# A change to a kernel

A Trainium2 kernel in raw Bass. Each change is traced through the code before it is run; then its result is given, and at the end why.

## The inputs

From the reference program:

~~~python
kernel_name = 'mk_seq_preln_d1_jaxref_r8_043018'
_drawn_inputs = setup_inputs
def setup_inputs(seed: int=0):
    np.random.seed(seed)
    _w = jnp.asarray
    def _L0_attn_setup():
        import jax, jax.numpy as jnp
        import numpy as np
        import math
        B, L, D, H = (32, 64, 512, 32)
        HD = D // H
        key = jax.random.key(seed)
        ks = jax.random.split(key, 9)
        s = 1.0 / math.sqrt(D)
        return {'x': jax.random.normal(ks[0], (B, L, D), jnp.float32), 'Wq': jax.random.normal(ks[1], (D, D), jnp.float32) * s, 'bq': jax.random.normal(ks[2], (D,), jnp.float32) * s, 'Wk': jax.random.normal(ks[3], (D, D), jnp.float32) * s, 'bk': jax.random.normal(ks[4], (D,), jnp.float32) * s, 'Wv': jax.random.normal(ks[5], (D, D), jnp.float32) * s, 'bv': jax.random.normal(ks[6], (D,), jnp.float32) * s, 'Wo': jax.random.normal(ks[7], (D, D), jnp.float32) * s, 'bo': jax.random.normal(ks[8], (D,), jnp.float32) * s}
    _L0_attn_in = _L0_attn_setup()
    def _L0_ffn_setup():
        import jax, jax.numpy as jnp
        import numpy as np
        B_, S, D = (4, 512, 512)
        E, R, O = (8, 16, 512)
        TOP_K = 2
        SCALING = 8.0 / R
        key = jax.random.key(seed)
        ks = jax.random.split(key, 5)
        x = jax.random.normal(ks[0], (B_, S, D), dtype=jnp.float32)
        router_w = jax.random.normal(ks[1], (E, D), dtype=jnp.float32) * (1.0 / np.sqrt(D))
        router_b = jax.random.normal(ks[2], (E,), dtype=jnp.float32) * 0.01
        A = jax.random.normal(ks[3], (E, R, D), dtype=jnp.float32) * (1.0 / np.sqrt(D))
        Bm = jax.random.normal(ks[4], (E, O, R), dtype=jnp.float32) * 0.02
        return {'x': x, 'router_w': router_w, 'router_b': router_b, 'A': A, 'Bm': Bm}
    _L0_ffn_in = _L0_ffn_setup()
    _d = {'L0_attn_x': _L0_attn_in['x'], 'L0_attn_Wq': _L0_attn_in['Wq'], 'L0_attn_bq': _L0_attn_in['bq'], 'L0_attn_Wk': _L0_attn_in['Wk'], 'L0_attn_bk': _L0_attn_in['bk'], 'L0_attn_Wv': _L0_attn_in['Wv'], 'L0_attn_bv': _L0_attn_in['bv'], 'L0_attn_Wo': _L0_attn_in['Wo'], 'L0_attn_bo': _L0_attn_in['bo'], 'L0_ffn_router_w': _L0_ffn_in['router_w'], 'L0_ffn_router_b': _L0_ffn_in['router_b'], 'L0_ffn_A': _L0_ffn_in['A'], 'L0_ffn_Bm': _L0_ffn_in['Bm']}
    _x0 = _d['L0_attn_x']
    _d['L0_attn_x'] = jax.random.normal(jax.random.fold_in(jax.random.key(seed), 1), (2, 1024, 512), dtype=_x0.dtype)
    del _x0
    return _d
def setup_inputs(seed=0):
    import zlib
    import numpy as np
    out = dict(_drawn_inputs(seed))
    spreads = {}
    factors = {'L0_attn_bq': 8.0, 'L0_attn_bk': 8.0, 'L0_ffn_router_b': 8.0}
    for name, (base, spread) in spreads.items():
        noise = np.random.default_rng([zlib.crc32(name.encode()), seed]).standard_normal(out[name].shape)
        drawn = base * np.exp(spread * noise) if base else spread * noise
        out[name] = jnp.asarray(drawn.astype(out[name].dtype))
    for name, factor in factors.items():
        out[name] = (out[name] * factor).astype(out[name].dtype)
    return out
~~~

## The kernel

This version passes the check below. Parts that the changes do not touch are left out, as marked.

~~~python
from contextlib import ExitStack
import concourse.bass as bass
from concourse import mybir
ALU = mybir.AluOpType
ACT = mybir.ActivationFunctionType
AX = mybir.AxisListType
F32 = mybir.dt.float32
BF16 = mybir.dt.bfloat16
P = 128
BATCH, L, D = 2, 1024, 512
H, HD = 32, 16
E, R, TOP = 8, 16, 2
# ... lines 13 to 16 left out
TT = L // P
KC = D // P
HG = 4
NG = H // HG
CH = 512
NCH = L // CH
TPC = CH // P
SLOT = P // HG
NEG = -1e30
LOW = -3e38
PARTS = 3
Q_PART = (0, 0, 0, 1, 1, 2)
K_PART = (0, 1, 2, 0, 1, 0)
TERMS = HD * len(Q_PART)
MROWS = 2
STEPS = [(c, kb, CH - P * max(0, kb - TPC * c)) for c in range(NCH) for kb in range(TPC * (c + 1))]
NS = len(STEPS)
# ... lines 34 to 36 left out
UNITS = []
# ... lines 38 to 42 left out
NU = len(UNITS)
DIAG_UNITS = [v for v in range(NU) if UNITS[v][4]]
PV_LAG = 2
NSPLIT = 2 * KC * NCH
STACK_DMAS = 2 * len(Q_PART)
BODY = 3
LOOPS = (NG - 2) // BODY
UNIT_STEPS = 9
EARLY = 9
def cut(units, steps):
    step_cost = [STEPS[s][2] + P for s in steps]
    unit_cost = [UNITS[v][3] + P for v in units]
    dealt, v = {}, 0
    for x, s in enumerate(steps):
        start = v
        while v < len(units) and sum(unit_cost[:v + 1]) * sum(step_cost) <= sum(unit_cost) * sum(step_cost[:x + 1]):
            v += 1
        dealt[s] = units[start:v]
    assert v == len(units)
    return dealt
DEALT = {**cut(range(EARLY, NU), range(UNIT_STEPS)), **cut(range(EARLY), range(UNIT_STEPS, NS))}
def units_of(s):
    return [("unit" if s < UNIT_STEPS else "early", v) for v in DEALT[s]]
# ... lines 66 to 102 stand in the diff
PROJ_BANK, PROJ_BANKS = 2, 4
ST_BANK = 2
NPROJ = NSPLIT + TT
LAPS = [len(range(r, NG, BODY)) for r in range(BODY)]
POOL_CONSTS = 9
VEC_CONSTS = 3 + E
FIRST_MAX, LAST_MAX = NSPLIT // KC + 5, NPROJ - 4
def head_items(u):
    if FIRST_MAX <= u <= LAST_MAX:
        n, k = LAST_MAX + 1 - FIRST_MAX, u - FIRST_MAX
        return [("unit", v) for v in range(NU * k // n, NU * (k + 1) // n)]
    if u == LAST_MAX + 1:
        return ["max rows"]
    n, k = NPROJ - 2 - LAST_MAX, u - LAST_MAX - 2
    return [("early", v) for v in range(EARLY * k // n, EARLY * (k + 1) // n)] if k >= 0 else []
def split_unit(u):
    return u // (2 * NCH), u % 2, u // 2 % NCH
def tiles_before(u):
    if u == 0:
        return range(0, TPC)
    return range(TPC + 2 * (u - 1), TPC + 2 * u) if u <= 2 else range(0)
def block_kernel(nc, x, wq, bq, wk, bk, wv, bv, wo, bo, rw, rb, la, lb, out):
    parts = nc.dram_tensor("qk_parts", [BATCH, 2, PARTS, D, L], BF16).ap()
    with ExitStack() as ctx:
        def sb(name, shape, dt=F32):
            return ctx.enter_context(nc.sbuf_tensor(name, shape, dt))
        def sem(name):
            return ctx.enter_context(nc.semaphore(name))
        ident = sb("ident", [P, P])
# ... lines 132 to 140 left out
        rb_row = sb("rb_row", [P, E])
        rank = sb("rank", [P, TT, E])
        x_in = sb("x_in", [P, XR, D])
        ln_stat = sb("ln_stat", [P, 2, 6])
        ln_mv = sb("ln_mv", [P, 2, 2])
        ln_var = sb("ln_var", [P, 2])
        ln_rstd = sb("ln_rstd", [P, 2])
        minus_half = sb("minus_half", [P, 1])
        xh = sb("xh", [P, 2, D])
        xhT = sb("xhT", [P, KC, L])
        att = xhT[:, :, :].rearrange("p a b -> p (a b)").rearrange("p (t d) -> p t d", t=TT)
        qf = sb("qf", [P, 2, CH])
        rest = sb("rest", [P, 2, CH])
        split = sb("split", [P, 2, PARTS, CH], BF16)
        v_sb = sb("v_sb", [P, TT, D])
        x2 = v_sb
        vg = sb("vg", [P, BODY, TT, HG, SLOT])
        qs = sb("qs", [P, BODY, HG, L], BF16)
        ks = sb("ks", [P, BODY, HG, L], BF16)
        mx = sb("mx", [P, NCH, HG * TT])
        mf = sb("mf", [P, HG * TT])
        mb = sb("mb", [P, P], BF16)
        mt = sb("mt", [P, P], BF16)
# ... lines 164 to 170 stand in the diff
        hw = pt_flat[:, 0:TT * ER].rearrange("p (t n) -> p t n", t=TT)
        hwT = sb("hwT", [P, 2, TPC, P])
        rt = sb("rt", [P, 7, TT, E])
        rs = sb("rs", [P, 8, TT])
        banks = ctx.enter_context(nc.psum_tensor("banks", [P, 8, CH], F32))
        O_BANK = 6
        LOGIT_BANK, H_BANK = 6, 2
        RING_BANKS = (0, 1, 7)
# ... lines 179 to 183 left out
        s_stack = [sem(f"stack_loaded{i}") for i in range(BODY)]
        s_mrow = sem("max_rows_loaded")
        s_y = sem("y_stored")
        s_pool = sem("pool_consts")
        s_vec = sem("vector_consts")
# ... lines 189 to 204 left out
        s_filled = sem("ring_bank_filled")
        s_emptied = sem("ring_bank_emptied")
        s_neg = sem("minus_one_rows_copied")
# ... lines 208 to 220 stand in the diff
        s_wo = sem("att_projected")
        s_x2 = sem("x2_ready")
        s_lg = sem("router_logits")
# ... lines 224 to 232 left out
        def group_loop(eng, b, group):
            group(b * NG, 0, 0, True, False)
            with eng.Fori(0, LOOPS) as k:
                for q in range(BODY):
# ... lines 237 to 241 left out
        def _(sp):
            with sp.Fori(0, BATCH) as b:
                parts_b = parts[bass.ds(b, 1)]
                x_b = x[bass.ds(b, 1)]
                for i in range(TT):
                    if i >= XR:
                        sp.wait_ge(s_xh, b * (2 * TT) + (i - XR + 1))
                    sp.dma_start(x_in[:, i % XR, :], x_b[0, i * P:(i + 1) * P, :]).then_inc(s_x[i % XR], 16)
                def store_parts(u):
                    t, w, c = split_unit(u)
                    sp.wait_ge(s_q1, b * NSPLIT + u + 1)
                    sp.wait_ge(s_q3, b * NSPLIT + u + 1)
                    dst = parts_b[0, w, :, t * P:(t + 1) * P, c * CH:(c + 1) * CH].rearrange("s d l -> d s l")
                    sp.dma_start(dst, split[:, u % 2, :, :]).then_inc(s_parts[u % 4], 16)
                def load_block(g, r, k):
                    w, n = k // len(Q_PART), k % len(Q_PART)
                    dst, part = ((qs, Q_PART[n]), (ks, K_PART[n]))[w]
                    src = parts_b[0, w, part, bass.ds(g * (HG * HD), HG * HD), :]
                    sp.dma_start(dst[n * HD:(n + 1) * HD, r, :, :],
                                 src.rearrange("(j d) l -> d j l", j=HG)).then_inc(s_stack[r], 16)
                def load_stack(g, r):
# ... lines 263 to 269 stand in the diff
                                     mt[m * HG * TT:(m + 1) * HG * TT, :]).then_inc(s_mrow, 16)
                per_unit = 4
                blocks = [(g, k) for g in range(BODY) for k in range(STACK_DMAS)]
                for u in range(NSPLIT):
# ... lines 274 to 276 left out
                    for g, k in blocks[(u - NSPLIT // KC) * per_unit:(u - NSPLIT // KC + 1) * per_unit]:
                        if k == 0:
                            t = g * KC // NG
                            for q in range(4):
                                sp.wait_ge(s_parts[q], b * (16 * NSPLIT // 4) + 16 * (t + 1))
                            sp.nop(nofuse=True)
                        load_block(g, g, k)
                for k in range(4):
                    sp.wait_ge(s_parts[k], b * (16 * NSPLIT // 4) + 16 * KC)
                sp.nop(nofuse=True)
# ... lines 287 to 293 stand in the diff
                for i in range(TT):
                    if i >= XR:
                        sp.wait_ge(s_x2, b * TT + (i - XR + 1))
                    sp.dma_start(x_in[:, i % XR, :], x_b[0, i * P:(i + 1) * P, :]).then_inc(s_x[i % XR], 16)
                sp.wait_ge(s_x2, b * TT + TT)
                sp.nop(nofuse=True)
            sp.wait_ge(s_y, BATCH * TT * 16 + 1)
        @block.gpsimd
        def _(pool):
            pool.memset(ident[:, :], 0.0).then_inc(s_pool, 1)
            pool.memset(ident_b[:, :], 0.0).then_inc(s_pool, 1)
            pool.memset(strip[:, :], 0.0).then_inc(s_pool, 1)
            pool.memset(vg[:, :, :, :, :], 0.0).then_inc(s_pool, 1)
            pool.memset(minus_half[:, :], -0.5).then_inc(s_pool, 1)
            pool.wait_ge(s_pool, 5)
            for m in (ident, ident_b):
                pool.affine_select(out=m[:, :], in_=m[:, :], compare_op=ALU.not_equal, fill=1.0, base=0,
                                   pattern=[[-1, P]], channel_multiplier=1).then_inc(s_pool, 1)
            pool.affine_select(out=strip[:, CH - P:], in_=strip[:, CH - P:], compare_op=ALU.is_ge, fill=NEG, base=0,
                               pattern=[[-1, P]], channel_multiplier=1).then_inc(s_pool, 1)
            pool.memset(vg[:, :, :, :, HD:HD + 1], 1.0).then_inc(s_pool, 1)
            pool.wait_ge(s_pool, POOL_CONSTS)
            pool.wait_ge(s_vec, VEC_CONSTS)
            for i in range(BODY):
                first = 1 if i == 0 else 0
                pool.dma_start(ks[TERMS:TERMS + MROWS, i, first:HG, :],
                               ks[TERMS:TERMS + MROWS, 0, 0, :].unsqueeze(1).to_broadcast([MROWS, HG - first, L])
                               ).then_inc(s_neg, 16)
            with pool.Fori(0, BATCH) as b:
                def copy_v(n, g, r):
                    pool.tensor_copy(vg[:, r, :, :, 0:HD],
                                     v_sb[:, :, bass.ds(g * (HG * HD), HG * HD)].rearrange("p t (j d) -> p t j d", j=HG)
                                     ).then_inc(s_vg, 1)
                def inverse_deviation(m):
                    pool.wait_ge(s_var, b * (2 * TT) + (m + 1))
                    pool.tensor_tensor(out=ln_rstd[:, m % 2:m % 2 + 1], in0=ln_var[:, m % 2:m % 2 + 1],
                                       in1=minus_half[:, :], op=ALU.pow).then_inc(s_rstd, 1)
                for i in range(TT):
                    inverse_deviation(i)
# ... lines 333 to 351 stand in the diff
                    pool.tensor_tensor(out=x_in[:, i % XR, :], in0=x_in[:, i % XR, :], in1=bo_row[:, :],
                                       op=ALU.add).then_inc(s_xb, 1)
                    if i:
# ... lines 355 to 357 left out
        def _(act):
# ... lines 359 to 369 left out
            for row, src in ((bv_row, bv), (bo_row, bo), (rb_row, rb)):
                n = src.shape[0]
                act.dma_start(row[:, :], src.rearrange("(a n) -> a n", a=1).to_broadcast([P, n])).then_inc(s_small, 16)
# ... lines 373 to 377 left out
            with act.Fori(0, BATCH) as b:
                def copy_transposed(i):
                    act.wait_ge(s_xT, b * (2 * TT) + (i + 1))
                    act.activation(xhT[:, :, i * P:(i + 1) * P], banks[:, i % 2, :].rearrange("p (k c) -> p k c", k=KC),
                                   ACT.Copy).then_inc(s_xTc, 1)
                act.wait_ge(s_bias, 2 * 16)
                act.activation(bias_q[:, :], bias_qk[:, 0, :], ACT.Copy, scale=Q_SCALE).then_inc(s_bias_q, 1)
# ... lines 385 to 387 left out
                for u in range(NSPLIT):
# ... lines 389 to 395 left out
                    src = banks[:, PROJ_BANK + u % PROJ_BANKS, :]
                    bias, scale = (bias_q[:, t:t + 1], Q_SCALE) if w == 0 else (bias_qk[:, 1, t:t + 1], 1.0)
                    act.activation(qf[:, u % 2, :], src, ACT.Identity, bias=bias,
                                   scale=scale).then_inc(s_qf, 1)
                    act.activation(split[:, u % 2, 0, :], src, ACT.Identity, bias=bias,
                                   scale=scale).then_inc(s_q1, 1)
# ... lines 402 to 423 stand in the diff
                        if i >= 2:
                            act.wait_ge(s_wo, b * TT + (i - 1))
                        act.activation(attT[:, i % 2, :, :], banks[:, i % 2, :].rearrange("p (k c) -> p k c", k=KC),
                                       ACT.Copy).then_inc(s_aTc, 1)
                    if 0 <= i - 3 < TT:
                        a = i - 3
                        act.wait_ge(s_xT, b * (2 * TT) + (TT + a + 1))
                        act.activation(x2T[:, a, :, :], banks[:, 4 + a % 2, :].rearrange("p (k c) -> p k c", k=KC),
                                       ACT.Copy).then_inc(s_xTc, 1)
                act.wait_ge(s_rt, b * ROUTER_OPS + RT_EXP)
                act.activation(rt[:, 2, :, :], rt[:, 1, :, :], ACT.Exp).then_inc(s_re, 1)
                for q in range(TT // TPC):
                    act.wait_ge(s_hT, b * (TT // TPC) + (q + 1))
                    act.activation(hwT[:, q, :, :], banks[:, q, :].rearrange("p (t c) -> p t c", t=TPC),
                                   ACT.Copy).then_inc(s_hTc, 1)
                out_b = out[bass.ds(b, 1)]
                for i in range(TT):
                    act.wait_ge(s_out, b * TT + (i + 1))
                    act.dma_start(out_b[0, i * P:(i + 1) * P, :], x2[:, i, :]).then_inc(s_y, 16)
        @block.vector
        def _(dve):
            dve.memset(mx[:, :, :], LOW).then_inc(s_vec, 1)
            dve.memset(mb[:, :], 0.0).then_inc(s_vec, 1)
            dve.memset(ks[TERMS:TERMS + MROWS, 0, 0, :], -1.0).then_inc(s_vec, 1)
            for e in range(E):
                dve.memset(rank[:, :, e:e + 1], float(E - e)).then_inc(s_vec, 1)
            dve.nop(nofuse=True).then_inc(s_y, 1)
            dve.wait_ge(s_vec, VEC_CONSTS)
            dve.wait_ge(s_pool, POOL_CONSTS)
            with dve.Fori(0, BATCH) as b:
                def moments(src, m):
                    k = m % 2
                    dve.bn_stats(ln_stat[:, k, :], src).then_inc(s_stat, 1)
# ... lines 457 to 461 left out
                def normed(src, i, m):
# ... lines 463 to 466 left out
                    dve.tensor_scalar(xh[:, k, :], src, ln_mv[:, k, 0:1], ln_rstd[:, k:k + 1],
                                      ALU.subtract, ALU.mult).then_inc(s_xh, 1)
                for i in range(TT + 1):
                    if i < TT:
                        dve.wait_ge(s_x[i % XR], b * (16 * 2 * TT // XR) + 16 * (i // XR + 1))
                        moments(x_in[:, i % XR, :], i)
                    if i:
                        normed(x_in[:, (i - 1) % XR, :], i - 1, i - 1)
                def filled(k):
                    dve.wait_ge(s_filled, b * RING_ROW + k + 1)
                def unit_max(v, base, at, slot):
                    i, j, k0, w, diag = UNITS[v]
                    dst = mx[:, k0 // CH, j * TT + i:j * TT + i + 1]
                    bank = banks[:, RING_BANKS[slot(at[v])], :]
                    filled(base + at[v])
                    if diag:
                        m = DIAG_UNITS.index(v)
                        if m >= JUNK:
                            dve.wait_ge(s_emptied, b * RING_ROW + base + (at[DIAG_UNITS[m - JUNK]] + 1))
                        dve.nop(nofuse=True)
                        dve.tensor_tensor_reduce(junk[:, m % JUNK, 0:w], bank[:, 0:w], strip[:, CH - w:CH],
                                                 1.0, LOW, ALU.add, ALU.max, dst).then_inc(s_emptied, 1)
# ... lines 489 to 514 stand in the diff
                        dve.wait_ge(s_qf, b * NSPLIT + (u + 1))
                        dve.wait_ge(s_q1, b * NSPLIT + (u + 1))
                        dve.tensor_tensor(out=rest[:, k, :], in0=qf[:, k, :], in1=split[:, k, 0, :],
                                          op=ALU.subtract).then_inc(s_r1, 1)
                    def part_2():
                        dve.wait_ge(s_r1, b * NSPLIT + (u + 1))
                        dve.tensor_copy(split[:, k, 1, :], rest[:, k, :]).then_inc(s_q2, 1)
                    def part_3():
                        dve.wait_ge(s_q2, b * NSPLIT + (u + 1))
                        dve.tensor_tensor(out=split[:, k, 2, :], in0=rest[:, k, :], in1=split[:, k, 1, :],
                                          op=ALU.subtract).then_inc(s_q3, 1)
                    return [rest_1, part_2, part_3]
# ... lines 527 to 535 left out
                own = {v: v for v in range(NU)}
                for u in range(NPROJ + 1):
# ... lines 538 to 540 left out
                    elif u - 1 >= NSPLIT:
                        jobs = copy_v(u - 1 - NSPLIT)
                    items = head_items(u) if u < NPROJ else []
                    for k in range(max(len(jobs), len(items))):
                        if k < len(jobs):
                            jobs[k]()
                        if k >= len(items):
                            continue
                        if items[k] == "max rows":
                            copy_max_rows(NU, NU % RING)
# ... lines 551 to 580 stand in the diff
                        dve.wait_ge(s_xb, b * TT + (i + 1))
                        dve.tensor_tensor(out=x2[:, i, :], in0=banks[:, 2 + i % 2, :], in1=x_in[:, i % XR, :],
                                          op=ALU.add).then_inc(s_x2, 1)
# ... lines 584 to 592 left out
                def over_experts(x):
                    return x.unsqueeze(2).to_broadcast([P, TT, E])
# ... lines 595 to 624 left out
                for q in range(TT // TPC):
                    dve.wait_ge(s_h, b * (TT // TPC) + (q + 1))
                    tiles = slice(q * TPC, (q + 1) * TPC)
                    dve.tensor_tensor(out=hw[:, tiles, :].rearrange("p t (e r) -> p t e r", e=E),
                                      in0=banks[:, H_BANK + q, :].rearrange("p (t e r) -> p t e r", t=TPC, e=E),
                                      in1=logits[:, tiles, :].unsqueeze(3).to_broadcast([P, TPC, E, R]),
                                      op=ALU.mult).then_inc(s_hw, 1)
# ... lines 632 to 636 left out
        def _(pe):
            pe.wait_ge(s_pool, POOL_CONSTS)
            with pe.Fori(0, BATCH) as b:
# ... lines 640 to 654 left out
                def project(u, between):
# ... lines 656 to 658 left out
                    bank = banks[:, PROJ_BANK + u % PROJ_BANKS, :]
                    if u < NSPLIT:
                        t, w, c = split_unit(u)
                        n = "qk"[w]
                        if u in (0, 2):
                            pe.wait_ge(s_xTc, b * (2 * TT) + (c + 1) * TPC)
# ... lines 665 to 670 left out
                    for k in range(KC):
# ... lines 672 to 680 left out
                        for x in between[len(between) * k // KC:len(between) * (k + 1) // KC]:
                            if x == "max rows":
                                turn_max(b * NG, NU, NU % RING)
                            elif x[0] == "unit":
                                unit_scores(0, x[1], x[1], x[1] % RING, x[1] < RING)
                            else:
                                unit_scores(1, x[1], NU + 1 + x[1], (NU + 1 + x[1]) % RING)
                def emptied(k):
                    pe.wait_ge(s_emptied, b * RING_ROW + k - (RING - 1))
                def unit_scores(r, v, k, slot, fresh=False):
                    i, j, k0, w, diag = UNITS[v]
                    if not fresh:
# ... lines 693 to 713 stand in the diff
                        pe.wait_ge(s_vg, n + 1)
                        if not first:
                            pe.wait_ge(s_ot, n * NCH)
                    if s == LAST[0] + 1:
                        pe.wait_ge(s_ot, n * NCH + 1)
                    for j in range(HG):
# ... lines 720 to 731 stand in the diff
                    pe.transpose(banks[:, RING_BANKS[slot], :].bitcast(BF16)[:, 0:P], mb[:, :],
                                 ident_b[:, :]).then_inc(s_filled, 1)
                def stack_ready(g, r):
                    q = (r + 2) % BODY
# ... lines 736 to 738 left out
                    else:
                        fills = g * (fill // BODY) + (2 - q + BODY) * (fill // BODY)
# ... lines 741 to 746 left out
                    project(u, head_items(u))
                pe.wait_ge(s_v, b * TT + (TT - 2))
# ... lines 749 to 787 stand in the diff
                    if i < TT:
# ... lines 789 to 800 stand in the diff
                        if a >= 2:
                            pe.wait_ge(s_x2, b * TT + (a - 1))
                        for k in range(KC):
                            m = pe.matmul(banks[:, 2 + a % 2, :], attT[:, a % 2, k, :], w_sb["o"][:, k, :],
# ... lines 805 to 826 left out
                for q in range(TT // TPC):
                    pe.wait_ge(s_hw, b * (TT // TPC) + (q + 1))
# ... lines 829 to 831 left out
                for i in range(TT):
                    if i % TPC == 0:
                        pe.wait_ge(s_hTc, b * (TT // TPC) + (i // TPC + 1))
# ... lines 835 to 838 left out
def kernel(**inputs):
# ... lines 840 to 856 left out
    for name, a in data.items():
        a = _np.ascontiguousarray(a)
        arrays[f"in_{name}"] = a
        args.append(nc.dram_tensor(f"in_{name}", a.shape, _mybir.dt.from_np(a.dtype), kind="ExternalInput").ap())
    args.append(nc.dram_tensor("out_x", f["L0_attn_x"].shape, F32, kind="ExternalOutput").ap())
# ... lines 862 to 864 left out
~~~

## The check

Each version is built for the chip and then run in the instruction-level simulator with its race detector on. The run must end, and the outputs must be finite and agree with the reference within bounds. A version can fail by a data race, a semaphore race, a deadlock, NaN or inf, wrong values, a read of memory that it has not written, or a refusal by the build. The simulator fills memory that was never written with NaN and refuses most reads of bytes that still belong to an earlier tile.

## Change 1, to the kernel above

~~~diff
--- before.py
+++ after.py
@@ -66,37 +66,44 @@
 LAST_UNIT_STEP = UNIT_STEPS - 1
 OT_PREV_STEP, OT_STEP, MT_STEP = PV_LAG, LAST[0] + PV_LAG + 1, LAST_UNIT_STEP + 1
 RING = 3
-def ring_items(first, last):
+MT_PLACE = 2
+def step_items(s):
+    items = units_of(s)
+    return items[:MT_PLACE] + ["max rows"] + items[MT_PLACE:] if s == MT_STEP else items
+RING_ITEMS = [x for s in range(NS) for x in step_items(s)]
+HEAD_ITEMS = NU + 1 + EARLY
+GROUP_ITEMS = len(RING_ITEMS)
+RING_ROW = HEAD_ITEMS + (NG - 1) * GROUP_ITEMS
+assert GROUP_ITEMS * BODY % RING == 0
+def ring_base(g):
+    return HEAD_ITEMS + g * GROUP_ITEMS
+def ring_slot(r, at):
+    return (HEAD_ITEMS + r * GROUP_ITEMS + at) % RING
+def pair_items(first):
     items = []
     for s in range(NS):
-        if not last:
-            items += units_of(s)
+        items += [("scores", s, 0), ("scores", s, 1)]
         if s == OT_PREV_STEP and not first:
             items.append("out of the group before")
         if s == OT_STEP:
             items.append("out")
-        if s == MT_STEP and not last:
-            items.append("max rows")
     return items
-HEAD_ITEMS = NU + 1 + EARLY
-GROUP_ITEMS = len(ring_items(False, False))
-RING_ROW = HEAD_ITEMS + len(ring_items(True, False)) + (NG - 2) * GROUP_ITEMS + len(ring_items(False, True)) + 1
-assert GROUP_ITEMS % RING == 0 and RING_ROW % RING == 0
-def ring_base(g, first):
-    return HEAD_ITEMS if first else g * GROUP_ITEMS + (HEAD_ITEMS + len(ring_items(True, False)) - GROUP_ITEMS)
-def ring_slot(first, at):
-    return (ring_base(0, first) + at) % RING
+PAIR_GROUP = 2 * NS + NCH
+PAIR_ROW = NG * PAIR_GROUP
+assert PAIR_GROUP % 2 == 0
+def pair_base(g, first):
+    return 0 if first else g * PAIR_GROUP - 1
+def pair_slot(k, first):
+    return (pair_base(1, first) + k) % 2
 def unit_places(first):
     if first:
         places = {v: v - EARLY for v in range(EARLY)}
     else:
-        before = ring_items(False, False)
-        places = {v: before.index(("early", v)) - len(before) for v in range(EARLY)}
-    places.update({x[1]: k for k, x in enumerate(ring_items(first, False)) if x[0] == "unit"})
+        places = {v: RING_ITEMS.index(("early", v)) - GROUP_ITEMS for v in range(EARLY)}
+    places.update({x[1]: k for k, x in enumerate(RING_ITEMS) if x[0] == "unit"})
     return places
 ROUTER_OPS = 22
 RT_EXP = 3
-ST_PAIRS = 2 * NS
 PB = 3
 XR = 4
 JUNK = 2
@@ -164,7 +171,7 @@
         junk = sb("junk", [P, JUNK, CH], BF16)
         pt = sb("pt", [P, PB, HG, CH])
         oT = sb("oT", [P, NCH, CH])
-        rden = sb("rden", [P, 2, HG * TPC])
+        turned = sb("turned", [P, NCH, CH])
         attT = sb("attT", [P, 2, KC, P])
         x2T = att[:, :, :].rearrange("p t (k c) -> p t k c", k=KC)
         pt_flat = pt[:, :, :, :].rearrange("p a b c -> p (a b c)")
@@ -208,13 +215,13 @@
         s_mf = sem("row_max")
         s_m1 = sem("row_max_part1")
         s_mb = sem("row_max_parts")
-        s_st = sem("scores_T")
-        s_exp = sem("probs_T")
+        s_pair = sem("pair_filled")
+        s_pair_free = sem("pair_emptied")
         s_mask = sem("probs_masked")
         s_vg = sem("v_group_copied")
         s_pv = sem("pv_done")
         s_ot = sem("out_T_copied")
-        s_rd = sem("denominators_inverted")
+        s_on = sem("out_normalised")
         s_aT = sem("att_transposed")
         s_aTc = sem("att_T_copied")
         s_xb = sem("x_plus_bias")
@@ -263,7 +270,7 @@
                     for k in range(STACK_DMAS):
                         load_block(g, r, k)
                 def load_max_rows(g, r):
-                    k = ring_base(g - 1, g == 1) + ring_items(g == 1, False).index("max rows") if g else NU
+                    k = ring_base(g - 1) + RING_ITEMS.index("max rows") if g else NU
                     sp.wait_ge(s_emptied, b * RING_ROW + (k + 1))
                     for m in range(MROWS):
                         sp.dma_start(qs[TERMS + m:TERMS + m + 1, r, :, :].rearrange("p j l -> p (j l)"),
@@ -287,7 +294,7 @@
                 load_max_rows(0, 0)
                 for g in range(NG - BODY):
                     load_max_rows(g + 1, (g + 1) % BODY)
-                    sp.wait_ge(s_st, b * (NG * ST_PAIRS) + (g + 1) * ST_PAIRS)
+                    sp.wait_ge(s_pair, b * PAIR_ROW + pair_base(g + 1, False))
                     load_stack(g + BODY, g % BODY)
                 for g in range(NG - BODY + 1, NG):
                     load_max_rows(g, g % BODY)
@@ -333,19 +340,30 @@
                 pool.wait_ge(s_v, b * TT + TT)
                 pool.nop(nofuse=True)
                 copy_v(b * NG, 0, 0)
+                def normalise(n, g, c, k):
+                    pool.wait_ge(s_pair_free, b * PAIR_ROW + k + 1)
+                    src = turned[:, c, :].rearrange("p (t j s) -> p t j s", t=TPC, j=HG)
+                    dst = att[:, c * TPC:(c + 1) * TPC, bass.ds(g * (HG * HD), HG * HD)]
+                    pool.tensor_tensor(out=dst.rearrange("p t (j d) -> p t j d", j=HG), in0=src[:, :, :, 0:HD],
+                                       in1=src[:, :, :, HD:HD + 1].to_broadcast([P, TPC, HG, HD]),
+                                       op=ALU.divide).then_inc(s_on, 1)
                 def group(n, g, r, first, last):
-                    d = 0
+                    items, base = pair_items(first), pair_base(g, first)
                     for s in range(NS):
+                        if s == OT_PREV_STEP + 1 and not first:
+                            normalise(n - 1, g - 1, 1, base + items.index("out of the group before"))
+                        if s == OT_STEP + 1:
+                            normalise(n, g, 0, base + items.index("out"))
                         if DIAG[s]:
-                            pool.wait_ge(s_exp, n * ST_PAIRS + 2 * (s + 1))
+                            pool.wait_ge(s_pair_free, b * PAIR_ROW + base + items.index(("scores", s, 1)) + 1)
                             pool.nop(nofuse=True)
                             blk = pt[:, s % PB, :, 0:P]
                             pool.affine_select(out=blk, in_=blk, compare_op=ALU.is_ge, fill=0.0, base=0,
                                                pattern=[[0, HG], [1, P]], channel_multiplier=-1).then_inc(s_mask, 1)
-                            d += 1
                         if s == LAST[0] + 1 and not last:
                             copy_v(n + 1, g + 1, (r + 1) % BODY)
                 group_loop(pool, b, group)
+                normalise(b * NG + (NG - 1), NG - 1, 1, PAIR_ROW - 1)
                 for i in range(TT):
                     pool.wait_ge(s_x[i % XR], b * (16 * 2 * TT // XR) + 16 * (TT // XR + i // XR + 1))
                     pool.wait_ge(s_small, SMALL)
@@ -402,22 +420,37 @@
                 def copy_out(n, c):
                     act.wait_ge(s_pv, n * NS + (LAST[c] + 1))
                     act.activation(oT[:, c, :], banks[:, O_BANK, :], ACT.Copy).then_inc(s_ot, 1)
+                def copy_turned(n, c, k, slot):
+                    act.wait_ge(s_pair, b * PAIR_ROW + k + 1)
+                    act.activation(turned[:, c, :], banks[:, ST_BANK + 2 * slot, :], ACT.Copy).then_inc(s_pair_free, 1)
                 def group(n, g, r, first, last):
+                    items, base = pair_items(first), pair_base(g, first)
                     for s, (c, kb, w) in enumerate(STEPS):
                         for hp in range(2):
-                            q = 2 * s + hp
-                            act.wait_ge(s_st, n * ST_PAIRS + (q + 1))
+                            k = items.index(("scores", s, hp))
+                            bank = ST_BANK + 2 * pair_slot(k, first)
+                            act.wait_ge(s_pair, b * PAIR_ROW + base + k + 1)
                             if not (first and s < PB):
                                 act.wait_ge(s_pv, n * NS + (s - PB + 1))
                             act.activation(pt[:, s % PB, 2 * hp:2 * hp + 2, 0:w],
-                                           banks[:, ST_BANK + 2 * (q % 2):ST_BANK + 2 * (q % 2) + 2, 0:w],
-                                           ACT.Exp).then_inc(s_exp, 1)
+                                           banks[:, bank:bank + 2, 0:w], ACT.Exp).then_inc(s_pair_free, 1)
                             if hp == 0 and s == PV_LAG - 1 and not first:
                                 copy_out(n - 1, 1)
                             if hp == 0 and s == LAST[0] + PV_LAG:
                                 copy_out(n, 0)
+                        if s == OT_PREV_STEP and not first:
+                            k = items.index("out of the group before")
+                            act.wait_ge(s_on, n * NCH - 1)
+                            copy_turned(n - 1, 1, base + k, pair_slot(k, first))
+                        if s == OT_STEP:
+                            k = items.index("out")
+                            if not first:
+                                act.wait_ge(s_on, n * NCH - 1)
+                            copy_turned(n, 0, base + k, pair_slot(k, first))
                 group_loop(act, b, group)
                 copy_out(b * NG + (NG - 1), 1)
+                act.wait_ge(s_on, b * (NG * NCH) + (NG * NCH - 2))
+                copy_turned(b * NG + (NG - 1), 1, PAIR_ROW - 1, (PAIR_ROW - 1) % 2)
                 for i in range(TT + 3):
                     if i < TT:
                         act.wait_ge(s_aT, b * TT + (i + 1))
@@ -489,26 +522,21 @@
                     else:
                         dve.tensor_reduce(dst, bank, AX.X, ALU.max).then_inc(s_emptied, 1)
                 def max_parts(n, base, at):
-                    dve.wait_ge(s_emptied, b * RING_ROW + base + (at[NU - 1] + 1))
-                    dve.tensor_tensor(out=mf[:, :], in0=mx[:, 0, :], in1=mx[:, 1, :], op=ALU.max).then_inc(s_mf, 1)
-                    dve.wait_ge(s_mf, n + 1)
-                    dve.tensor_copy(mb[:, 0:HG * TT], mf[:, :]).then_inc(s_m1, 1)
-                    dve.wait_ge(s_m1, n + 1)
-                    dve.tensor_tensor(out=mb[:, HG * TT:2 * HG * TT], in0=mf[:, :], in1=mb[:, 0:HG * TT],
-                                      op=ALU.subtract).then_inc(s_mb, 1)
+                    def row_max():
+                        dve.wait_ge(s_emptied, b * RING_ROW + base + (at[NU - 1] + 1))
+                        dve.tensor_tensor(out=mf[:, :], in0=mx[:, 0, :], in1=mx[:, 1, :], op=ALU.max).then_inc(s_mf, 1)
+                    def part_1():
+                        dve.wait_ge(s_mf, n + 1)
+                        dve.tensor_copy(mb[:, 0:HG * TT], mf[:, :]).then_inc(s_m1, 1)
+                    def part_2():
+                        dve.wait_ge(s_m1, n + 1)
+                        dve.tensor_tensor(out=mb[:, HG * TT:2 * HG * TT], in0=mf[:, :], in1=mb[:, 0:HG * TT],
+                                          op=ALU.subtract).then_inc(s_mb, 1)
+                    return [row_max, part_1, part_2]
                 def copy_max_rows(k, slot):
                     filled(k)
                     dve.tensor_copy(mt[0:MROWS * HG * TT, :],
                                     banks[0:MROWS * HG * TT, RING_BANKS[slot], :].bitcast(BF16)[:, 0:P]).then_inc(s_emptied, 1)
-                def normalise(n, g, c, k, slot):
-                    src = banks[:, RING_BANKS[slot], :].rearrange("p (t j s) -> p t j s", t=TPC, j=HG)
-                    den = rden[:, c, :].rearrange("p (t j) -> p t j", t=TPC)
-                    filled(k)
-                    dve.reciprocal(den, src[:, :, :, HD]).then_inc(s_rd, 1)
-                    dve.wait_ge(s_rd, n * NCH + (c + 1))
-                    dst = att[:, c * TPC:(c + 1) * TPC, bass.ds(g * (HG * HD), HG * HD)]
-                    dve.tensor_tensor(out=dst.rearrange("p t (j d) -> p t j d", j=HG), in0=src[:, :, :, 0:HD],
-                                      in1=den.unsqueeze(3).to_broadcast([P, TPC, HG, HD]), op=ALU.mult).then_inc(s_emptied, 1)
                 def split_rest(u):
                     k = u % 2
                     def rest_1():
@@ -551,30 +579,32 @@
                         elif items[k][0] == "unit":
                             unit_max(items[k][1], 0, own, lambda at: at % RING)
                             if items[k][1] == NU - 1:
-                                max_parts(b * NG, 0, own)
+                                for operation in max_parts(b * NG, 0, own):
+                                    operation()
                         else:
                             unit_max(items[k][1], NU + 1, own, lambda at: (NU + 1 + at) % RING)
                 def group(n, g, r, first, last):
-                    items, base = ring_items(first, last), ring_base(g, first)
-                    places = unit_places(first)
-                    early = {x[1]: k for k, x in enumerate(items) if x[0] == "early"}
+                    if last:
+                        return
+                    base, places = ring_base(g), unit_places(first)
+                    early = {x[1]: k for k, x in enumerate(RING_ITEMS) if x[0] == "early"}
                     def slot(k):
-                        return ring_slot(first, k)
-                    for k, x in enumerate(items):
+                        return ring_slot(r, k)
+                    left = []
+                    for k, x in enumerate(RING_ITEMS):
                         if x[0] == "unit":
                             unit_max(x[1], base, places, slot)
                             if x[1] == NU - 1:
-                                max_parts(n + 1, base, places)
+                                left = max_parts(n + 1, base, places)
+                                left.pop(0)()
                         elif x[0] == "early":
                             unit_max(x[1], base, early, slot)
-                        elif x == "max rows":
+                            if left:
+                                left.pop(0)()
+                        else:
+                            assert not left
                             copy_max_rows(base + k, slot(k))
-                        elif x == "out":
-                            normalise(n, g, 0, base + k, slot(k))
-                        else:
-                            normalise(n - 1, g - 1, 1, base + k, slot(k))
                 group_loop(dve, b, group)
-                normalise(b * NG + (NG - 1), NG - 1, 1, RING_ROW - 1, (RING_ROW - 1) % RING)
                 for i in range(TT + 1):
                     if i < TT:
                         dve.wait_ge(s_wo, b * TT + (i + 1))
@@ -693,21 +723,23 @@
                         emptied(k)
                     pe.matmul(banks[:, RING_BANKS[slot], 0:w], qs[0:TERMS, r, j, i * P:(i + 1) * P],
                               ks[0:TERMS, r, j, k0:k0 + w], start=True, stop=True).then_inc(s_filled, 1)
-                def scores_T(n, r, s, hp, first):
+                def pair_free(k):
+                    pe.wait_ge(s_pair_free, b * PAIR_ROW + k - 1)
+                def scores_T(r, s, hp, g, first):
                     c, kb, w = STEPS[s]
-                    q = 2 * s + hp
-                    if first and q == 1:
+                    k = pair_items(first).index(("scores", s, hp))
+                    bank = ST_BANK + 2 * pair_slot(k, first)
+                    if first and k == 1:
                         pe.wait_ge(s_v, b * TT + TT)
-                    if not (first and q < 2):
-                        pe.wait_ge(s_exp, n * ST_PAIRS + (q - 1))
+                    if not (first and k < 2):
+                        pair_free(pair_base(g, first) + k)
                     for j in range(2 * hp, 2 * hp + 2):
-                        m = pe.matmul(banks[:, ST_BANK + 2 * hp + j % 2, 0:w],
-                                      ks[0:TERMS + MROWS, r, j, kb * P:(kb + 1) * P],
+                        m = pe.matmul(banks[:, bank + j % 2, 0:w], ks[0:TERMS + MROWS, r, j, kb * P:(kb + 1) * P],
                                       qs[0:TERMS + MROWS, r, j, (c + 1) * CH - w:(c + 1) * CH], start=True, stop=True)
-                    m.then_inc(s_st, 1)
-                def pv(n, r, s, first):
+                    m.then_inc(s_pair, 1)
+                def pv(n, r, s, exps, first):
                     c, kb, w = STEPS[s]
-                    pe.wait_ge(s_exp, n * ST_PAIRS + 2 * (s + 1))
+                    pe.wait_ge(s_pair_free, b * PAIR_ROW + exps)
                     if DIAG[s]:
                         pe.wait_ge(s_mask, n * ND + sum(DIAG[:s + 1]))
                     if s == 0:
@@ -720,12 +752,16 @@
                         m = pe.matmul(banks[j * SLOT:(j + 1) * SLOT, O_BANK, CH - w:CH], vg[:, r, kb, j, :],
                                       pt[:, s % PB, j, 0:w], start=(kb == 0), stop=(s == LAST[c]))
                     m.then_inc(s_pv, 1)
+                def exps_before(s):
+                    before = pair_items(False)
+                    return before.index(("scores", s, 1)) + 1 - len(before)
                 def turn_out(n, c, k, slot):
                     pe.wait_ge(s_ot, n * NCH + (c + 1))
-                    emptied(k)
+                    pair_free(k)
                     for t in range(TPC):
-                        m = pe.transpose(banks[:, RING_BANKS[slot], t * P:(t + 1) * P], oT[:, c, t * P:(t + 1) * P], ident[:, :])
-                    m.then_inc(s_filled, 1)
+                        m = pe.transpose(banks[:, ST_BANK + 2 * slot, t * P:(t + 1) * P], oT[:, c, t * P:(t + 1) * P],
+                                         ident[:, :])
+                    m.then_inc(s_pair, 1)
                 def turn_max(n, k, slot):
                     pe.wait_ge(s_mb, n + 1)
                     emptied(k)
@@ -749,39 +785,39 @@
                 pe.wait_ge(s_neg, 16 * BODY)
                 def group(n, g, r, first, last):
                     pe.wait_ge(s_mrow, n * (16 * MROWS) + 16 * MROWS)
-                    items, base = ring_items(first, last), ring_base(g, first)
+                    pairs, base = pair_items(first), pair_base(g, first)
                     for s in range(NS):
-                        units = [] if last else units_of(s)
-                        cuts = [len(units) * x // 4 for x in range(5)]
-                        def some_units(a, z):
-                            for kind, v in units[cuts[a]:cuts[z]]:
-                                k = items.index((kind, v))
-                                ahead = 1 if kind == "unit" else 2
-                                unit_scores((r + ahead) % BODY, v, base + k, ring_slot(first, k))
-                        scores_T(n, r, s, 0, first)
+                        items = [] if last else step_items(s)
+                        cuts = [len(items) * x // 4 for x in range(5)]
+                        def some_items(a, z):
+                            for x in items[cuts[a]:cuts[z]]:
+                                k = RING_ITEMS.index(x)
+                                if x == "max rows":
+                                    turn_max(n + 1, ring_base(g) + k, ring_slot(r, k))
+                                else:
+                                    ahead = 1 if x[0] == "unit" else 2
+                                    unit_scores((r + ahead) % BODY, x[1], ring_base(g) + k, ring_slot(r, k))
+                        scores_T(r, s, 0, g, first)
                         if s == UNIT_STEPS and not last:
                             stack_ready(g, r)
-                        some_units(0, 1)
+                        some_items(0, 1)
                         if s >= PV_LAG:
-                            pv(n, r, s - PV_LAG, first)
+                            pv(n, r, s - PV_LAG, base + pairs.index(("scores", s - PV_LAG, 1)) + 1, first)
                         elif not first:
-                            pv(n - 1, (r - 1) % BODY, NS + s - PV_LAG, False)
-                        some_units(1, 2)
-                        scores_T(n, r, s, 1, first)
-                        some_units(2, 4)
+                            t = NS + s - PV_LAG
+                            pv(n - 1, (r - 1) % BODY, t, base + exps_before(t), False)
+                        some_items(1, 2)
+                        scores_T(r, s, 1, g, first)
+                        some_items(2, 4)
                         if s == OT_PREV_STEP and not first:
-                            k = items.index("out of the group before")
-                            turn_out(n - 1, 1, base + k, ring_slot(first, k))
+                            k = pairs.index("out of the group before")
+                            turn_out(n - 1, 1, base + k, pair_slot(k, first))
                         if s == OT_STEP:
-                            k = items.index("out")
-                            turn_out(n, 0, base + k, ring_slot(first, k))
-                        if s == MT_STEP and not last:
-                            k = items.index("max rows")
-                            turn_max(n + 1, base + k, ring_slot(first, k))
+                            k = pairs.index("out")
+                            turn_out(n, 0, base + k, pair_slot(k, first))
                 group_loop(pe, b, group)
                 for s in range(NS - PV_LAG, NS):
-                    pv(b * NG + (NG - 1), (NG - 1) % BODY, s, False)
-                assert RING_BANKS[(RING_ROW - 1) % RING] > 1
+                    pv(b * NG + (NG - 1), (NG - 1) % BODY, s, PAIR_ROW - 1 + exps_before(s), False)
                 pe.wait_ge(s_w["o"], 16)
                 pe.wait_ge(s_small, SMALL)
                 for i in range(TT + 4):
@@ -789,12 +825,13 @@
                         if i >= 2:
                             pe.wait_ge(s_aTc, b * TT + (i - 1))
                         if i == 0:
-                            pe.wait_ge(s_emptied, b * RING_ROW + (RING_ROW - 1))
+                            pe.wait_ge(s_emptied, b * RING_ROW + RING_ROW)
+                            pe.wait_ge(s_on, b * (NG * NCH) + (NG * NCH - 1))
                         if i == TPC:
-                            pe.wait_ge(s_emptied, b * RING_ROW + RING_ROW)
+                            pe.wait_ge(s_on, b * (NG * NCH) + NG * NCH)
                         transpose_tile(i % 2, att[:, i, :], s_aT)
                         if i == 1:
-                            turn_out(b * NG + (NG - 1), 1, RING_ROW - 1, (RING_ROW - 1) % RING)
+                            turn_out(b * NG + (NG - 1), 1, PAIR_ROW - 1, (PAIR_ROW - 1) % 2)
                     if 0 <= i - 1 < TT:
                         a = i - 1
                         pe.wait_ge(s_aTc, b * TT + (a + 1))
~~~

### Trace

1. Hunks in order.
- Constants: `ring_items` becomes `RING_ITEMS` (units, early units, "max rows" only). New `pair_items`, `PAIR_GROUP`, `PAIR_ROW`, `pair_base`, `pair_slot`. `RING_ROW` is recomputed.
- Buffers: `rden` goes and `turned` [P, 2, 512] fp32 comes.
- Semaphores: `s_st`, `s_exp`, `s_rd` become `s_pair`, `s_pair_free`, `s_on`.
- SP: indices of `load_max_rows`, and the wait before `load_stack`.
- Pool: takes over `normalise` with `ALU.divide`; mask waits use `s_pair_free`.
- ACT: `copy_turned` from banks 2 or 4; exp banks come from `pair_slot`.
- DVE: `max_parts` becomes three closures spread among early units; `normalise` is removed; the last group returns.
- PE: `scores_T`, `pv` and `turn_out` use pair indices; `turn_max` moves in among the items of step 9; the tail waits change.

2. Pair counts. NS = 12 and NG = 8, so `PAIR_GROUP` = 26 and `PAIR_ROW` = 208. Group 0 has 24 + 1 = 25 items and groups 1 to 7 have 26 each: 25 + 182 = 207, plus the tail item is 208. `pair_base(1)` = 25, `pair_base(7)` = 181, and 181 + 26 = 207 is the tail item. Every later base is odd, so `pair_slot` is parity of the row position. The numbers agree.

3. Is the order of increments on `s_pair` and `s_pair_free` the item order? PE issues scores(s,0), scores(s,1), then `turn_out` at s = 2 and s = 6. ACT does exp(s,0), exp(s,1), then `copy_turned` at the same steps. Each semaphore has one incrementing engine, so no different increment can meet a wait.

4. `pair_free(k)` waits for k - 1 frees, which makes item k - 2 free: the previous user of that slot. Middle trip, group 1, s = 2: out-prev is local index 6, row 31, slot 1, bank 4; it waits for 30 frees, so item 29 = scores(2,0) on banks 4,5 is read. Items 0 and 1 are covered by `s_v` (6 frees projection banks 2 and 3, 8 frees 4 and 5).

5. `pv` waits. For g = 1, `exps_before(10)` = 24 - 26 = -2 and 25 - 2 = 23; in group 0, scores(10,1) is index 22, so count 23 is right. At the end 207 - 2 = 205, and 181 + 23 + 1 = 205.

6. `turned` reuse. `s_on` runs: group n, c = 0 is number 2n + 1; c = 1 is 2n + 2. `copy_turned(n,0)` needs number 2n - 1, and the wait is `n * NCH - 1`. `copy_turned(n-1,1)` needs 2n - 2 and waits for 2n - 1. The tail needs 14 and waits for `NG * NCH - 2` = 14. In batch 1, group 0 has no wait, but PE waited for `s_on` = 16 in batch 0 before the transposes that ACT itself waited for.

7. Can these waits lock? Group n, s = 2: PE `turn_out` needs `copy_out(n-1,1)`, done by ACT at s = 1 after pv(11), issued in step 1. Then ACT copies, and Pool divides at its s = 3, before mask 3, which pv(3) needs only at PE step 5. At s = 6, `copy_out(n,0)` was at ACT s = 5 after pv(3). scores(7,1) needs out freed, and ACT then needs only an old `s_on`. The chain moves.

8. Ring counts. The old assert 51 % 3 suits NU = 48, since causal tiling gives 12 units per head. `GROUP_ITEMS` = 49, `HEAD_ITEMS` = 58, `RING_ROW` = 58 + 7·49 = 401. Group 4 has base 254, 254 % 3 = 2; r = 1 gives 107 % 3 = 2. The row is no longer a multiple of 3, but slots restart each batch and PE waits `s_emptied` for the whole row before the tail reuses banks 0 and 1. Group 7 has no ring items on PE or DVE.

9. `turn_max` sits after two early units. Does step 9 deal at least two? Even with two units at 640 and seven at 256, 1280 lies below 4/9 of 3072 = 1365, so yes. DVE pops `row_max` after unit 47, `part_1` after early 0, `part_2` after early 1, then meets "max rows" with `left` empty. PE's `s_mb` wait can be met.

10. What now stands between `row_max` and early 0? `row_max` reads all of `mx`; the next DVE instruction, `unit_max` of early 0, writes a column of `mx`. The wait on `s_mf` has moved to after it, and `filled` follows only item k - 3. So the write-after-read rests on DVE program order alone. The Trainium skill calls the VectorE queue strict FIFO and says the next operation starts after the pipe empties unless it is not held; its measured hazards are reads after writes. A later write overtaking an earlier read is not described there. The values are safe if program order holds; whether the detector asks for a semaphore here is the open point.

11. The RAW chain mf → mb stays waited by `s_mf` and `s_m1`. For `junk`, early diagonals 0 and 1 have no own wait, but `row_max`'s wait on `s_emptied` through `at[NU - 1]` precedes them.

12. SP. `s_pair >= pair_base(g + 1)` is the count of all group g's items, whose last is scores(11,1); the stack r = g % 3 is then unread. `load_max_rows` waits for the new "max rows" index plus one.

13. Pool operands: `turned`, `att` are SBUF, so GpSimd's ban on PSUM is respected. Columns t·128 + j·32 + 16 hold the denominator from `vg`'s ones; `HD:HD + 1` broadcasts over 16. `ALU.divide` on Pool is not settled by the Trainium skill; the same engine already runs `ALU.pow`. `att` aliases `xhT`, whose projections finished under Pool's `s_v` wait.

14. Tail. Item 207 is slot 1, bank 4; `pair_free` needs 206, so item 205 is read. PE issues `turn_out` at i = 1 after transposes to banks 0 and 1, with ACT waiting in `copy_turned` before its attT copies; PE's first `s_aTc` wait follows `turn_out`. Projections use banks 2 and 3, freed at 207 by pv(11)'s wait. Bank 4 for x2 comes after `s_aTc`, hence after the ACT copy in order. Tiles 4 to 7 wait `s_on` = 16.

15. Space. `turned` adds 4096 bytes and `rden` returns 128. Visible buffers: ident 512, rb_row and rank 288, x_in 8192, ln and minus_half 84, xh 4096, xhT 16384, qf, rest, split 14336, v_sb 16384, vg 12288, qs and ks 49152, mx, mf, mb, mt 896, junk 2048, pt 24576, oT, turned, attT, hwT 16384, rt and rs 2048: 167668. The left-out tensors cannot be read; four fp32 weights (32768) and the usual rows, strip and adapters suggest about 43700 more, near 211400 of about 212,800. This is tight, and not provable from the print.

16. Weighing. All counts, slots and chains agree. The riskiest new access is early 0's write of `mx` behind `row_max`, closed by VectorE's in-order queue. The residual doubts are a detector complaint there, the space total, and `divide` on Pool. The forecast is a pass.

Verdict before the run: it passes the check (chance of passing: 72 in 100).

### Result

The version was refused by the build.

~~~text
AssertionError: tensor_tensor on nc.gpsimd: divide with in0 dt.float32, in1 dt.float32 and out dt.float32 has no Pool-engine datapath: with a floating-point out the Pool engine runs only pow, or add, subtract and mult on floating-point inputs (neuron-cc: NCC_IBIR766 "the Pool engine only supports pow/add/subtract/mult for float TensorTensor", or NCC_IXCG966 / NCC_IXCG083 when in0 is a 32- or 64-bit integer); use nc.vector.tensor_tensor
  line 365, in _: group_loop(pool, b, group)
  line 241, in group_loop: group(b * NG, 0, 0, True, False)
  line 356, in group: normalise(n, g, 0, base + items.index("out"))
  line 347, in normalise: pool.tensor_tensor(out=dst.rearrange("p t (j d) -> p t j d", j=HG), in0=src[:, :, :, 0:HD],
~~~

## Trying a fix

The build refuses `ALU.divide` in Pool's new `normalise`: its operands are float32, and with a float output Pool's `tensor_tensor` runs only pow, add, subtract and mult. The change moved the division from VectorE, where it was `reciprocal` and `mult`, and set off the refusal with `op=ALU.divide`. Step 13 left that operation open. A repair that keeps the work on Pool must express the quotient in operations that Pool has: raise the denominators to -1 with `pow`, then `mult`. The second reads what the first wrote, so it needs a semaphore wait, as `s_rd` gave before. An exponent tensor of -1 must be supplied. The traceback's call at line 356 is group 0's; all other normalisations share this body, and no other printed Pool operation divides.

~~~diff
--- before.py
+++ after.py
@@ -112,5 +112,5 @@
 NPROJ = NSPLIT + TT
 LAPS = [len(range(r, NG, BODY)) for r in range(BODY)]
-POOL_CONSTS = 9
+POOL_CONSTS = 10
 VEC_CONSTS = 3 + E
 FIRST_MAX, LAST_MAX = NSPLIT // KC + 5, NPROJ - 4
@@ -154,4 +154,5 @@
         ln_rstd = sb("ln_rstd", [P, 2])
         minus_half = sb("minus_half", [P, 1])
+        minus_one = sb("minus_one", [P, HG * TPC])
         xh = sb("xh", [P, 2, D])
         xhT = sb("xhT", [P, KC, L])
@@ -223,4 +224,5 @@
         s_ot = sem("out_T_copied")
         s_on = sem("out_normalised")
+        s_rd = sem("denominators_inverted")
         s_aT = sem("att_transposed")
         s_aTc = sem("att_T_copied")
@@ -320,4 +322,5 @@
                                pattern=[[-1, P]], channel_multiplier=1).then_inc(s_pool, 1)
             pool.memset(vg[:, :, :, :, HD:HD + 1], 1.0).then_inc(s_pool, 1)
+            pool.memset(minus_one[:, :], -1.0).then_inc(s_pool, 1)
             pool.wait_ge(s_pool, POOL_CONSTS)
             pool.wait_ge(s_vec, VEC_CONSTS)
@@ -343,9 +346,12 @@
                 def normalise(n, g, c, k):
                     pool.wait_ge(s_pair_free, b * PAIR_ROW + k + 1)
+                    den = turned[:, c, :].rearrange("p (q s) -> p q s", s=SLOT)[:, :, HD]
+                    pool.tensor_tensor(out=den, in0=den, in1=minus_one[:, :], op=ALU.pow).then_inc(s_rd, 1)
+                    pool.wait_ge(s_rd, n * NCH + (c + 1))
                     src = turned[:, c, :].rearrange("p (t j s) -> p t j s", t=TPC, j=HG)
                     dst = att[:, c * TPC:(c + 1) * TPC, bass.ds(g * (HG * HD), HG * HD)]
                     pool.tensor_tensor(out=dst.rearrange("p t (j d) -> p t j d", j=HG), in0=src[:, :, :, 0:HD],
                                        in1=src[:, :, :, HD:HD + 1].to_broadcast([P, TPC, HG, HD]),
-                                       op=ALU.divide).then_inc(s_on, 1)
+                                       op=ALU.mult).then_inc(s_on, 1)
                 def group(n, g, r, first, last):
                     items, base = pair_items(first), pair_base(g, first)
~~~

Both operations are on the message's list. `s_rd` counts 2n + 1 and 2n + 2 in Pool's own order, and `s_on` still follows the last use of `turned`. The tenth constant is counted in `POOL_CONSTS`, and the earlier wait for 5 is unchanged. The exponent takes 64 bytes, half of what `rden` returned. The remaining risks are the `mx` write after read of step 10 and faults that the refusal hid. A pass is more likely than not. Chance of passing: 77 in 100.

The patched version failed with a data race.

~~~text
RaceCondition: Single-core race (core 0)
WRITE(mx) without proper synchronization with prior op READ(mx) which is DVE instruction #264, but this WRITE is only synchronized with DVE instructions through #263.
Prior Instruction I-3200 : DVE TensorTensor wait:S[ring_bank_emptied]>=R[DVE_tmp_3193] out=[dt.float32@mf_set:[[32, 128], [1, 32]]] in=[dt.float32@mx_set:[[64, 128], [1, 32]], dt.float32@mx_set+32:[[64, 128], [1, 32]]] op=AluOpType.max  update:S[row_max]++1
[cut]
~~~

### A second try, on top of the first

The first fault is gone: the build accepts `pow` and `mult` on Pool, and a race that the refusal hid now shows. Instruction #264 is `row_max`, the `ALU.max` that reads both halves of `mx` and raises `s_mf`. The `WRITE(mx)` that follows is synchronized with VectorE only through #263. The change set this off: its loop over `RING_ITEMS` runs `row_max` after unit 47, then early unit 0, whose `unit_max` writes a column of `mx`, and only then `part_1`, where the wait on `s_mf` now stands. Step 10 named this access; queue order does not satisfy the check. A repair can complete `row_max` before any early unit writes. Moving that wait to the end of `row_max` covers early 0 and `part_1` alike. The message is cut after #264's line.

~~~diff
--- before.py
+++ after.py
@@ -532,6 +532,6 @@
                         dve.wait_ge(s_emptied, b * RING_ROW + base + (at[NU - 1] + 1))
                         dve.tensor_tensor(out=mf[:, :], in0=mx[:, 0, :], in1=mx[:, 1, :], op=ALU.max).then_inc(s_mf, 1)
+                        dve.wait_ge(s_mf, n + 1)
                     def part_1():
-                        dve.wait_ge(s_mf, n + 1)
                         dve.tensor_copy(mb[:, 0:HG * TT], mf[:, :]).then_inc(s_m1, 1)
                     def part_2():
~~~

VectorE now passes the count that `row_max` raises before it meets early 0, so the write of `mx` follows the read. The wait needs only VectorE's own preceding instruction, so it cannot lock, and `part_1` still follows it before reading `mf`. No count or buffer changes. What remains is a further race or wrong value in the part of the run not yet reached, chiefly Pool's in-place `pow` and the reuse of `turned`. A pass is likely. Chance of passing: 82 in 100.

The patched version passed the check.

The run confirms that Pool builds and runs `pow` followed by `mult`, and that the moved wait ends the race on `mx`; the patched version was not run on a chip. Together the patches cure both faults for the check and keep division on Pool. The detector reported a missing order, not a wrong value, and no run shows whether the first patched version would meet this fault on a chip. A wait just before that unit, or a second `mx`, would be another repair. The in-place `pow` was not tested alone.

## Why change 1 failed

The deciding rule of the first fault is the build's: Pool's `tensor_tensor` is checked per operation and dtype, so values, waits and shapes play no part. Before the change the lines were safe because VectorE divided, with `dve.reciprocal` and `ALU.mult`. x · d⁻¹ is the same quotient up to rounding.

The rule of the second fault is the detector's: a write that follows a read of the same bytes on VectorE has to be ordered by a wait or an explicit drain, since place in the queue is not accepted. Before the change `max_parts` ran as one piece, and its wait on `s_mf` stood before every early unit of the groups.

On a chip. The build refuses this version, so no program exists and nothing reaches a chip.

The trace in hindsight. Step 13 went wrong. It left `ALU.divide` on Pool open, noted that "the same engine already runs `ALU.pow`", and went on. It took one legal operation as comfort for another. The print offered warning: the only float `tensor_tensor` operations shown on Pool were `ALU.pow` and `ALU.add`, and the old code divided on VectorE.

Step 10 found the second fault's access exactly and left open "whether the detector asks for a semaphore here"; the first try's run answered that it does. Step 16 was right to rank that access as the riskiest, but called it "closed by VectorE's in-order queue" and forecast a pass with the doubts about the detector and `divide` standing.

Step 15's doubt about space came to nothing: the patched version keeps `turned`, adds 64 bytes and passes.

To carry over. When a change moves an elementwise operation to Pool, check the operation itself and its dtypes, not only the memories: per this message, float `tensor_tensor` there allows pow, add, subtract and mult, not divide. When a change spreads a sequence among other work, check that each wait still stands before the first access that needs it.
